# Assignment of PSUM banks to score and exponential units in the attention schedule, with a third bank for some exponentials

A Trainium2 kernel in raw Bass, reviewed for correctness before it was run.

## The reference

~~~python
import numpy as np
import jax
import jax.numpy as jnp
def _softmax(x, axis=-1):
    return jax.nn.softmax(x, axis=axis)
def _gelu(x):
    return jax.nn.gelu(x, approximate=True)
def _silu(x):
    return jax.nn.silu(x)
def _sigmoid(x):
    return jax.nn.sigmoid(x)
def _layernorm(x, axis=-1, eps=1e-05):
    m = jnp.mean(x, axis=axis, keepdims=True)
    v = jnp.var(x, axis=axis, keepdims=True)
    return (x - m) / jnp.sqrt(v + eps)
def _scatter_add(tgt, idx, src, axis=0):
    return tgt.at[idx].add(src)
def _segment_sum(src, seg, n):
    return jax.ops.segment_sum(src, seg, n)
kernel_name = 'mk_pixart_resid_d1_seqx_r4_c5c29e'
def setup_inputs(seed: int=0):
    np.random.seed(seed)
    _w = jnp.asarray
    def _rec_inputs():
        import jax
        import jax.numpy as jnp
        _rk = jax.random.key(seed)
        x = -0.0002928 + 1 * jax.random.normal(jax.random.fold_in(_rk, 1), (8, 256, 512), jnp.float32)
        _lenS = 256 - jax.random.randint(jax.random.fold_in(_rk, 7), (8,), 0, max(1, 256 // 4) + 1, jnp.int32)
        _lenS2 = 256 - jax.random.randint(jax.random.fold_in(_rk, 8), (8,), 0, max(1, 256 // 4) + 1, jnp.int32)
        _ctx_2048P = jax.random.normal(jax.random.fold_in(_rk, 11), (8, 16, 512), jnp.float32)
        _ctx_2048c = jax.random.dirichlet(jax.random.fold_in(_rk, 511), 0.3 * jnp.ones((16,), jnp.float32), (8, 256))
        _ctx_2048t = jnp.einsum('bsk,bkd->bsd', _ctx_2048c, _ctx_2048P)
        _ctx_2048t = _ctx_2048t * jax.lax.rsqrt(jnp.mean(jnp.square(_ctx_2048t)) + 1e-12) * 0.953939
        ctx_2048 = -1.39393e-06 + 0.999914 * (_ctx_2048t + 0.3 * jax.random.normal(jax.random.fold_in(_rk, 611), (8, 256, 512), jnp.float32))
        itok_B_779_1933 = jax.random.randint(jax.random.fold_in(_rk, 12), (8,), 779, 1934, jnp.int32)
        return (x, ctx_2048, itok_B_779_1933)
    x, ctx_2048, itok_B_779_1933 = _rec_inputs()
    def _L0_xcond_setup():
        import jax, jax.numpy as jnp
        import numpy as np
        NUM_HEADS = 8
        HEAD_DIM = 64
        AVG_K_LENGTH = 20
        SCALE = 1.0 / (HEAD_DIM ** 0.5 * float(np.log(AVG_K_LENGTH)))
        key = jax.random.key(seed)
        k1, k2, k3, k4 = jax.random.split(key, 4)
        B, HD, LQ, LK = (4, NUM_HEADS * HEAD_DIM, 512, 512)
        q = jax.random.normal(k1, (B, HD, LQ), dtype=jnp.float32)
        k = jax.random.normal(k2, (B, HD, LK), dtype=jnp.float32)
        v = jax.random.normal(k3, (B, HD, LK), dtype=jnp.float32)
        k_length = jax.random.randint(k4, (B,), 128, LK + 1, dtype=jnp.int32)
        return {'q': q, 'k': k, 'v': v, 'k_length': k_length}
    _L0_xcond_all = _L0_xcond_setup()
    _L0_xcond_in = {k: v for k, v in _L0_xcond_all.items() if k in ()}
    del _L0_xcond_all
    def _L0_ffn_setup():
        import jax, jax.numpy as jnp
        import numpy as np
        from jax import lax
        DIM = 512
        E = 8
        K = 2
        RANK = 32
        CAP_FACTOR = 1.25
        def gelu(x):
            return jax.nn.gelu(x, approximate=False)
        def _moe_forward(x, gate_w, w1, b1, w2, b2, wd, wu, sw1, sb1, sw2, sb2, swd, swu):
            B, S, D = x.shape
            T = B * S
            cap = max(1, int(T * CAP_FACTOR / E))
            xt = x.reshape(T, D)
            logits = xt @ gate_w
            probs_full = jax.nn.softmax(logits, axis=-1)
            top_p, top_i = lax.top_k(probs_full, K)
            out = jnp.zeros_like(xt)
            for k in range(K):
                e = top_i[:, k]
                w = top_p[:, k]
                onehot = jax.nn.one_hot(e, E, dtype=jnp.int32)
                pos_all = jnp.cumsum(onehot, axis=0) - 1
                pos = jnp.take_along_axis(pos_all, e[:, None], axis=1)[:, 0]
                keep = pos < cap
                pos_c = jnp.where(keep, pos, cap)
                buf = jnp.zeros((E, cap, D), x.dtype).at[e, pos_c].set(xt * keep[:, None].astype(x.dtype), mode='drop')
                h = gelu(jnp.einsum('ecd,edf->ecf', buf, w1) + b1[:, None, :])
                y = jnp.einsum('ecf,efd->ecd', h, w2) + b2[:, None, :]
                a = jnp.einsum('ecr,erd->ecd', gelu(jnp.einsum('ecd,edr->ecr', buf, wd)), wu)
                y = y + a
                tok = y[e, jnp.minimum(pos_c, cap - 1)]
                out = out + tok * keep[:, None].astype(x.dtype) * w[:, None]
            sh = gelu(xt @ sw1 + sb1) @ sw2 + sb2
            sh = sh + gelu(xt @ swd) @ swu
            out = out + 0.2 * sh
            return out.reshape(B, S, D)
        key = jax.random.key(seed)
        ks = jax.random.split(key, 16)
        s = 0.02
        d, h = (DIM, 4 * DIM)
        inp = {'x': jax.random.normal(ks[0], (4, 512, d), dtype=jnp.float32), 'gate_w': jax.random.normal(ks[1], (d, E), dtype=jnp.float32) * s, 'w1': jax.random.normal(ks[2], (E, d, h), dtype=jnp.float32) * s, 'b1': jnp.zeros((E, h), dtype=jnp.float32), 'w2': jax.random.normal(ks[3], (E, h, d), dtype=jnp.float32) * s, 'b2': jnp.zeros((E, d), dtype=jnp.float32), 'wd': jax.random.normal(ks[4], (E, d, RANK), dtype=jnp.float32) * s, 'wu': jax.random.normal(ks[5], (E, RANK, d), dtype=jnp.float32) * s, 'sw1': jax.random.normal(ks[6], (d, h), dtype=jnp.float32) * s, 'sb1': jnp.zeros((h,), dtype=jnp.float32), 'sw2': jax.random.normal(ks[7], (h, d), dtype=jnp.float32) * s, 'sb2': jnp.zeros((d,), dtype=jnp.float32), 'swd': jax.random.normal(ks[8], (d, RANK), dtype=jnp.float32) * s, 'swu': jax.random.normal(ks[9], (RANK, d), dtype=jnp.float32) * s}
        return inp
    _L0_ffn_all = _L0_ffn_setup()
    _L0_ffn_in = {k: v for k, v in _L0_ffn_all.items() if k in ('gate_w', 'w1', 'b1', 'w2', 'b2', 'wd', 'wu', 'sw1', 'sb1', 'sw2', 'sb2', 'swd', 'swu')}
    del _L0_ffn_all
    return {'x': x, 'ctx_2048': ctx_2048, 'itok_B_779_1933': itok_B_779_1933, 'L0_ffn_gate_w': _L0_ffn_in['gate_w'], 'L0_ffn_w1': _L0_ffn_in['w1'], 'L0_ffn_b1': _L0_ffn_in['b1'], 'L0_ffn_w2': _L0_ffn_in['w2'], 'L0_ffn_b2': _L0_ffn_in['b2'], 'L0_ffn_wd': _L0_ffn_in['wd'], 'L0_ffn_wu': _L0_ffn_in['wu'], 'L0_ffn_sw1': _L0_ffn_in['sw1'], 'L0_ffn_sb1': _L0_ffn_in['sb1'], 'L0_ffn_sw2': _L0_ffn_in['sw2'], 'L0_ffn_sb2': _L0_ffn_in['sb2'], 'L0_ffn_swd': _L0_ffn_in['swd'], 'L0_ffn_swu': _L0_ffn_in['swu']}
def reference(x, ctx_2048, itok_B_779_1933, L0_ffn_gate_w, L0_ffn_w1, L0_ffn_b1, L0_ffn_w2, L0_ffn_b2, L0_ffn_wd, L0_ffn_wu, L0_ffn_sw1, L0_ffn_sb1, L0_ffn_sw2, L0_ffn_sb2, L0_ffn_swd, L0_ffn_swu):
    import jax
    import jax.numpy as jnp
    def _L0_xcond_ref(q, k, v, k_length):
        import jax, jax.numpy as jnp
        import numpy as np
        NUM_HEADS = 8
        HEAD_DIM = 64
        AVG_K_LENGTH = 20
        SCALE = 1.0 / (HEAD_DIM ** 0.5 * float(np.log(AVG_K_LENGTH)))
        b, hd, lq = q.shape
        lk = k.shape[-1]
        d = hd // NUM_HEADS
        qh = q.reshape(b, NUM_HEADS, d, lq)
        kh = k.reshape(b, NUM_HEADS, d, lk)
        vh = v.reshape(b, NUM_HEADS, d, lk)
        s = SCALE * jnp.log(k_length.astype(jnp.float32))[:, None, None, None]
        attn = jnp.einsum('bhdq,bhdk->bhqk', qh, kh)
        attn = jax.nn.softmax(s * attn, axis=-1)
        out = jnp.einsum('bhqk,bhdk->bhdq', attn, vh)
        return out.reshape(b, hd, lq)
    def _L0_ffn_ref(x, gate_w, w1, b1, w2, b2, wd, wu, sw1, sb1, sw2, sb2, swd, swu):
        import jax, jax.numpy as jnp
        import numpy as np
        from jax import lax
        DIM = 512
        E = 8
        K = 2
        RANK = 32
        CAP_FACTOR = 1.25
        def gelu(x):
            return jax.nn.gelu(x, approximate=False)
        def _moe_forward(x, gate_w, w1, b1, w2, b2, wd, wu, sw1, sb1, sw2, sb2, swd, swu):
            B, S, D = x.shape
            T = B * S
            cap = max(1, int(T * CAP_FACTOR / E))
            xt = x.reshape(T, D)
            logits = xt @ gate_w
            probs_full = jax.nn.softmax(logits, axis=-1)
            top_p, top_i = lax.top_k(probs_full, K)
            out = jnp.zeros_like(xt)
            for k in range(K):
                e = top_i[:, k]
                w = top_p[:, k]
                onehot = jax.nn.one_hot(e, E, dtype=jnp.int32)
                pos_all = jnp.cumsum(onehot, axis=0) - 1
                pos = jnp.take_along_axis(pos_all, e[:, None], axis=1)[:, 0]
                keep = pos < cap
                pos_c = jnp.where(keep, pos, cap)
                buf = jnp.zeros((E, cap, D), x.dtype).at[e, pos_c].set(xt * keep[:, None].astype(x.dtype), mode='drop')
                h = gelu(jnp.einsum('ecd,edf->ecf', buf, w1) + b1[:, None, :])
                y = jnp.einsum('ecf,efd->ecd', h, w2) + b2[:, None, :]
                a = jnp.einsum('ecr,erd->ecd', gelu(jnp.einsum('ecd,edr->ecr', buf, wd)), wu)
                y = y + a
                tok = y[e, jnp.minimum(pos_c, cap - 1)]
                out = out + tok * keep[:, None].astype(x.dtype) * w[:, None]
            sh = gelu(xt @ sw1 + sb1) @ sw2 + sb2
            sh = sh + gelu(xt @ swd) @ swu
            out = out + 0.2 * sh
            return out.reshape(B, S, D)
        return _moe_forward(x, gate_w, w1, b1, w2, b2, wd, wu, sw1, sb1, sw2, sb2, swd, swu)
    x = x + _L0_xcond_ref(_layernorm(x, axis=-1), ctx_2048, ctx_2048, itok_B_779_1933)
    x = x + _L0_ffn_ref(_layernorm(x, axis=-1), L0_ffn_gate_w, L0_ffn_w1, L0_ffn_b1, L0_ffn_w2, L0_ffn_b2, L0_ffn_wd, L0_ffn_wu, L0_ffn_sw1, L0_ffn_sb1, L0_ffn_sw2, L0_ffn_sb2, L0_ffn_swd, L0_ffn_swu)
    return x
_drawn_inputs = setup_inputs
def setup_inputs(seed=0):
    import zlib
    import numpy as np
    out = dict(_drawn_inputs(seed))
    spreads = {'L0_ffn_b1': (0.0, 0.734),
     'L0_ffn_b2': (0.0, 0.387),
     'L0_ffn_sb1': (0.0, 0.8),
     'L0_ffn_sb2': (0.0, 0.545)}
    factors = {'L0_ffn_wd': 8.0, 'L0_ffn_wu': 8.0, 'L0_ffn_swd': 8.0, 'L0_ffn_swu': 8.0}
    for name, (base, spread) in spreads.items():
        noise = np.random.default_rng([zlib.crc32(name.encode()), seed]).standard_normal(out[name].shape)
        drawn = base * np.exp(spread * noise) if base else spread * noise
        out[name] = jnp.asarray(drawn.astype(out[name].dtype))
    for name, factor in factors.items():
        out[name] = (out[name] * factor).astype(out[name].dtype)
    return out
~~~

## The kernel before

This version passed the check below.

Parts that the change does not touch are left out, as marked.

~~~python
from contextlib import ExitStack
import concourse.bass as bass
from concourse import mybir
import itertools
import numpy as np
F32 = mybir.dt.float32
BF16 = mybir.dt.bfloat16
I32 = mybir.dt.int32
U16 = mybir.dt.uint16
ALU = mybir.AluOpType
ACT = mybir.ActivationFunctionType
X_AXIS = mybir.AxisListType.X
P = 128
B, C, L = 8, 256, 512
T, D = B * C, L
HEADS, HD = 8, 32
GROUPS = T // P
GH = P // HD
QT = L // P
UNITS = GH * QT
SCALE = 1.0 / (64 ** 0.5 * float(np.log(20)))
EPS = 1e-5
E, TOPK, RANK = 8, 2, 32
F = 4 * D
CAP = int(T * 1.25 / E)
SLOTS = TOPK * CAP
CH = SLOTS // P
KB, FB = D // P, F // P
PASS = 256
FIRST = [0, *range(1, GROUPS, PASS // P), GROUPS]
PASSES = len(FIRST) - 1
DROPPED = 1 << 14
STACK = 6
WIDE = RANK * 3
RANK_TILES = P // RANK
RANK_COLS = SLOTS // RANK_TILES
NX, NS = 4, 4
NPH = 8
NST = 3
WINDOWS = GROUPS // 2
SUMMED = [2, *range(4, GROUPS)]
EARLY = 8
LATE = 8
PREP = 3
AHEAD = 10
ONES = 3
PARTS = [0, 10, 14, GROUPS]
MOST = max(b - a for a, b in zip(PARTS, PARTS[1:]))
ROWS = T + SLOTS
TURNS = [(1, 2), (2, 2), (3, 12)]
# ... lines 51 to 57 left out
def work_order():
    plan = []
    def add(*unit):
        plan.append(unit)
    def prepare(g, pause=4):
        for name, gaps in (("stats", 1), ("aggr", 1), ("rstd", pause), ("norm", 1), ("x_hi", 2), ("x_lo", 1), ("c_lo", 1), ("bounce", 1)):
# ... lines 64 to 103 left out
    def max_rows(g):
        add("rows", g)
        for h in range(GH):
            yield
            add("row", g, h)
    def scores(first, last):
        for n in range(first, last):
            g, i = divmod(n, UNITS)
            add("score", g, i % GH * QT + i // GH if g == 0 else i)
            yield
    def shared_up(p):
# ... lines 115 to 135 left out
    def scatter(part):
        for g in range(PARTS[part], PARTS[part + 1]):
            for k in range(TOPK):
                add("scatter", g, k)
                for _ in range(1 if part == len(PARTS) - 2 else 2):
                    yield
    def one_of(streams, n=1):
# ... lines 143 to 149 left out
    def exponentials_and_down(w):
        downs = [shared_down(w - 1, c) for c in range(len(groups_of(w - 1)))]
        last = w == WINDOWS - 1
        for k, g in enumerate((2 * w, 2 * w + 1)):
            score, rows = iter(()), max_rows(g + 1)
            if k == 1:
# ... lines 156 to 158 left out
            else:
                side = left_over[:]
                if not last:
                    side.append(prepare(g + 3, 2))
                score = scores((g + 1) * UNITS + UNITS - LATE, (g + 2) * UNITS)
            for i in range(UNITS):
                if g in SUMMED and i % 2 and i > GH:
                    sums.append((g * UNITS + i, (g, i // GH, i % GH // 2)))
                add("exp", g, i)
                if i >= (UNITS - EARLY if k else 2):
                    next(score, None)
                if k == 0:
                    if i == LATE + 2:
                        add("parts", g + 1)
                    elif i > LATE + 3:
                        next(rows, None)
                if last and k == 1 and i == 2:
                    add("first_stages")
                if i >= (ONES if k else 5):
                    one_of(side, 1 if k == 0 and i < LATE else 2)
                if not k or not last:
                    one_of(first_part)
# ... lines 181 to 186 left out
                one_of(downs, 2 if k == 0 and i < 2 else 1)
                if i % GH == 2 and (i > GH or k == 1):
                    value_step(*divmod(g * QT + i // GH - 1, QT))
                    if i < GH and g - 1 in SUMMED:
                        add("ones", g - 1)
            for _ in rows if k == 0 else ():
# ... lines 193 to 195 left out
    def up_pass(w):
        a, b = 2 * w, 2 * w + 1
        more = w < WINDOWS - 1
        def next_scores():
            for _ in scores((a + 2) * UNITS + (EARLY if w else AHEAD), (a + 3) * UNITS):
                yield
            add("parts", a + 2)
            for _ in scores((a + 3) * UNITS, (a + 4) * UNITS - LATE):
                yield
        score, rows = (next_scores(), max_rows(a + 2)) if more else (iter(()), iter(()))
# ... lines 206 to 211 left out
        ahead = prepare(a + 4) if a + 4 < GROUPS else iter(())
        for n, _ in enumerate(shared_up(w)):
            next(score, None)
            if n >= PREP:
# ... lines 216 to 258 left out
    def half_step(g, n):
        t, k = divmod(n, GH)
        if k < 2 and t < QT:
            add("values", g, t, k)
# ... lines 263 to 265 left out
    def first_scores():
# ... lines 267 to 278 left out
        score = scores(0, UNITS)
        for i, _ in enumerate(score):
            if i == 1:
                units(1, "norm", "x_hi", "x_lo", "c_lo", "store")
# ... lines 283 to 298 left out
    def first_exponentials():
# ... lines 300 to 305 left out
        for i in range(UNITS):
            add("exp", 0, i)
            next(score, None)
            if i in (3, 7, 11):
                add("w_split", 1 + i // GH)
            elif i > 3:
                low_pieces()
# ... lines 313 to 332 left out
    def second_exponentials():
        score = scores(2 * UNITS, 3 * UNITS)
        for i in range(UNITS):
            add("exp", 1, i)
            if i in (1, 4, 8, 11):
                add("w_split", 4 + (1, 4, 8, 11).index(i))
# ... lines 339 to 399 left out
    def last_downs():
        for p in range(PASSES - 2, PASSES):
            for c in range(len(groups_of(p))):
                yield from shared_down(p, c)
    add("experts")
# ... lines 405 to 438 left out
    add("e_y", E - 1, 0)
    return plan
def first_block(e):
    return 1 if e == E - 1 else 0
def build(nc, x, ctx_in, itok, gate_w, w1, b1, w2, b2, wd, wu, sw1, sb1, sw2, sb2, swd, swu, out):
    stack = ExitStack()
    with stack:
        def sb(name, shape, dt):
            return stack.enter_context(nc.sbuf_tensor(name, shape, dt))
        def sem(name):
            return stack.enter_context(nc.semaphore(name))
# ... lines 450 to 453 left out
        parts_dram = nc.dram_tensor("split_parts", [2, 4, P, L], BF16, kind="Internal").ap()
        xn_rows = nc.dram_tensor("normed_rows", [ROWS, 2 * D], BF16, kind="Internal").ap()
        table = nc.dram_tensor("slot_table", [E * SLOTS, 2], I32, kind="Internal").ap()
# ... lines 457 to 502 left out
        QS, KS = zip(*[[at(f"{n}{i}", [P, GH, L], BF16, 2) for n in ("QS", "KS")] for i in range(NS)])
        VT = [at(f"VT{i}", [P, L], F32, 4) for i in range(2)]
        shh, shl = (hidden[:, k * FB * PASS:(k + 1) * FB * PASS].rearrange("p (f n) -> p f n", n=PASS) for k in range(2))
        last_hh, last_hl = (hidden[:, 2 * FB * PASS + k * FB * P:][:, 0:FB * P].rearrange("p (f n) -> p f n", n=P) for k in range(2))
        late_stage = at("late_stage", [P, 2048], F32, 4)
        hstage = [part[:, k * 8:k * 8 + 8, :].rearrange("p f d -> p (f d)").bitcast(F32) for part in (w2h, w2l) for k in range(2)]
        hstage += [xt_stage[:, :], *(hidden[:, k * FB * PASS:(k + 1) * FB * PASS].bitcast(F32) for k in range(2)), late_stage[:, :]]
        prob = [hidden[:, 2 * FB * PASS + 2 * i * L:][:, 0:2 * L].bitcast(F32) for i in range(NPH)]
        split = [hidden[:, 2 * FB * PASS + (2 * NPH + 4 * i) * L:][:, 0:4 * L].rearrange("p (n l) -> p n l", l=L) for i in range(2)]
        prob_pairs = [hidden[:, 2 * FB * PASS + 4 * i * L:][:, 0:4 * L].bitcast(F32) for i in range(NPH // 2)]
        prob_sum = late_stage
        rowmax = [at(f"rowmax{i}", [P, UNITS], F32, 4) for i in range(2)]
        MS = at("MS", [P, UNITS, HD], BF16, 2)
        rden = at("rden", [P, L], F32, 4)
        rblock = at("rblock", [P, L // HD], F32, 4)
        x2s = [at(f"x2_{i}", [P, L], F32, 4) for i in range(2)]
        x2r = [at(f"x2r{i}", [P, 2, L], BF16, 2) for i in range(2)]
        x2t = at("x2t", [P, KB, P], F32, 4)
        stat = at("stat", [P, 2, 6], F32, 4)
        mv = at("mv", [P, 2, 4], F32, 4)
        scale_i = at("scale_i", [P, B], I32, 4)
        scale_f = at("scale_f", [P, B], F32, 4)
        scales = at("scales", [P, B], F32, 4)
        key, probs = (hf[i][:, 2 * PASS:].rearrange("p (g e) -> p g e", e=E) for i in range(2))
        onehot = at("onehot", [P, GROUPS, TOPK, E], BF16, 2)
        onehotb = onehot[:, :, :, :].rearrange("p g k e -> p g (k e)")
        earlier = b1rows[:, :].bitcast(BF16).rearrange("p (g k) -> p g k", k=TOPK * E)
        chosen = at("chosen", [P, MOST, TOPK * E], F32, 4)
        rank_of_e = at("rank_of_e", [P, E], F32, 4)
        first_slot = at("first_slot", [P, E], F32, 4)
        red = at("red", [P, GROUPS], F32, 4)
        rsum = at("rsum", [P, GROUPS], F32, 4)
        weight = at("weight", [P, GROUPS, TOPK], F32, 4)
        place = at("place", [P, GROUPS, TOPK], F32, 4)
        place0 = at("place0", [P, GROUPS, TOPK], F32, 4)
        keep = at("keep", [P, GROUPS, TOPK], F32, 4)
        slot_of = at("slot_of", [P, GROUPS, TOPK], I32, 4)
        entry = at("entry", [P, GROUPS, TOPK, 2], I32, 4)
        empty = slots[:, :, :, :].rearrange("p e c two -> p (e c) two")
        zrows = cin[0][:, :].bitcast(BF16)
        offset[0] = routing_start
        stage = [at(f"stage{i}", [P, 2048], F32, 4) for i in range(NST)]
        eth = [at(f"eth{i}", [P, KB, SLOTS], BF16, 2) for i in range(2)]
        etl = [at(f"etl{i}", [P, KB, SLOTS], BF16, 2) for i in range(2)]
        yT = at("yT", [P, KB, SLOTS], F32, 4)
        turned_low = nc.alloc_sbuf_tensor_at("turned_low", [P, CH, D], U16, offset=xt_offset)
        turned_rows = (turned_low, at("turned_high", [P, CH, D], U16, 2))
        def y_part(d, a):
            return yT[:, d, :].bitcast(U16)[:, a * SLOTS:(a + 1) * SLOTS]
        last_rows = [stage[c // 4][:, c % 4 * D:c % 4 * D + D] for c in range(CH)]
        offset[0] = gathered_start
        xg = at("xg", [P, CH, 2 * D], BF16, 2)
        PB = stack.enter_context(nc.psum_tensor("banks", [P, 8, 512], F32))
        def bank(i):
            return PB[:, i, :]
        s_pool = sem("s_pool")
        s_dve = sem("s_dve")
        s_act = sem("s_act")
        s_fills = sem("s_fills")
        s_scale = sem("s_scale")
        s_b2 = sem("s_b2")
        s_bias, s_biasc = sem("s_bias"), sem("s_biasc")
        s_small = sem("s_small")
        s_x = [sem(f"s_xin{i}") for i in range(NX)]
        s_c = [sem(f"s_cin{i}") for i in range(2)]
        s_eps, s_rstd, s_eps2, s_rstd2 = (sem(n) for n in ("s_eps", "s_rstd", "s_eps2", "s_rstd2"))
        s_norm, s_xhi, s_xth = sem("s_norm"), sem("s_xhi"), sem("s_xth")
        s_xlo, s_clo, s_khi = sem("s_xlo"), sem("s_clo"), sem("s_khi")
        s_parts, s_first_parts = sem("s_parts"), [sem(f"s_first_parts{i}") for i in range(2)]
        s_stack = [sem(f"s_stack{i}") for i in range(NS)]
        s_vt, s_vtc = sem("s_vt"), sem("s_vtc")
        s_score, s_max, s_ms, s_rows, s_row = (sem(n) for n in ("s_score", "s_max", "s_ms", "s_rows", "s_row"))
        s_st, s_exp = sem("s_st"), sem("s_exp")
        s_sum, s_ones = sem("s_sum"), sem("s_ones")
        s_pv, s_den, s_attn, s_out = (sem(n) for n in ("s_pv", "s_den", "s_attn", "s_out"))
        s_x1st = [sem(f"s_x1st{i}") for i in range(NX)]
        s_x2, s_x2r = sem("s_x2"), sem("s_x2r")
        s_x2st = [sem(f"s_x2st{i}") for i in range(2)]
        s_x2t, s_x2tc, s_gate, s_logit, s_xt = (sem(n) for n in ("s_x2t", "s_x2tc", "s_gate", "s_logit", "s_xt"))
        s_rank, s_low, s_up, s_gelu, s_rgelu = (sem(n) for n in ("s_rank", "s_low", "s_up", "s_gelu", "s_rgelu"))
        s_hha, s_hl = sem("s_hha"), sem("s_hl")
        s_down, s_y = sem("s_down"), sem("s_y")
        s_yst = [sem(f"s_yst{i}") for i in range(3)]
        s_last = sem("s_last")
        s_hstage = [sem(f"s_hstage{i}") for i in range(8)]
        s_stage = [sem(f"s_stage{i}") for i in range(NST)]
        s_whi, s_wlo, s_wlog = sem("s_whi"), sem("s_wlo"), sem("s_wlog")
        s_wd, s_wdc, s_wu, s_wuc, s_rankb = (sem(n) for n in ("s_wd", "s_wdc", "s_wu", "s_wuc", "s_rankb"))
        s_iota, s_fill, s_zero, s_spare = sem("s_iota"), sem("s_fill"), sem("s_zero"), sem("s_spare")
        s_rsub, s_rexp, s_counted, s_place, s_chosen, s_entry = (
            sem(n) for n in ("s_rsub", "s_rexp", "s_counted", "s_place", "s_chosen", "s_entry"))
        s_counts = sem("s_counts")
        s_scatter, s_table, s_others = sem("s_scatter"), sem("s_table"), sem("s_others")
        s_gather = [sem(f"s_gather{c}") for c in range(CH)]
        s_turned = sem("s_turned")
        s_ytc, s_yt = sem("s_ytc"), sem("s_yt")
        s_yturn, s_joined = sem("s_yturn"), sem("s_joined")
        CONSTANTS, FILLS = 9, NS + 3
        plan = work_order()
        nth, kinds = {}, {}
        for unit in plan:
            kinds[unit[0]] = kinds.get(unit[0], 0) + 1
            nth[unit] = kinds[unit[0]]
        score_bank, score_before, in_bank, last_first, taken = {}, {}, {}, {}, [0, 0]
        for unit in plan:
            if unit[0] in ("score", "exp"):
                _, g, i = unit
                w = g // 2
                first = w == 0 or (unit[0] == "score" and g == 2 and i < AHEAD)
                if unit[0] == "score" and i < EARLY and g % 2 == 0 and g > 2:
                    score_bank[unit] = 4 + i % 2
                    if i >= 2:
                        score_before[unit] = ("score", g, i - 2)
                elif unit[0] == "score" and i >= UNITS - LATE and g % 2 and g > 1:
                    score_bank[unit] = 2 + i % 2
                    if i >= UNITS - LATE + 2:
                        score_before[unit] = ("score", g, i - 2)
                else:
                    ring = (0, 6, 1, 7) if first else (0, 1)
                    b = ring[taken[first] % len(ring)]
                    taken[first] += 1
                    score_bank[unit] = b
                    score_before[unit] = in_bank.get(b)
                    in_bank[b] = unit
                    if first:
                        last_first[b] = unit
        shared_bank_of, shared_before, shared_unit, turn_bank, had, ring_turn = {}, {}, [], {}, {}, 0
        for unit in plan:
            if unit == ("place", 0):
                first_place = len(shared_unit)
            if (unit[0] in ("rank", "up") or (unit[0] == "down" and unit[3] == 0)
                    or (unit[0] == "turn" and unit[1] and unit[1] % 2 == 0)):
                wider = unit[0] == "up" and unit[1] >= PASSES - 2 and (unit[1] == PASSES - 1 or unit[2] >= 2)
                ring = (6, 7, 0, 1) if wider else (6, 7)
                b = ring[ring_turn % len(ring)]
                ring_turn += 1
                shared_bank_of[unit[:3]], shared_before[unit[:3]] = b, had.get(b)
                had[b] = unit[:3]
                shared_unit.append(unit[:3])
            if unit[0] == "turn":
                turn_bank[unit[1]] = shared_bank_of.get(unit, 5)
        exps_by = {unit: sum(u[0] == "exp" for u in plan[:n]) for n, unit in enumerate(plan) if unit[0] == "scatter"}
        lows_by_fills = sum(unit[0] == "w_lo" for unit in plan[:plan.index(("fills", 1))])
        def place_bank(part):
            return (shared_bank_of[shared_unit[first_place]], 2, 5)[part]
        def sum_no(g, t, j):
            return 6 * SUMMED.index(g) + 2 * max(t - 1, 0) + j + 1
        def up_no(p, fb):
            return p * FB + fb + 1
        def e_up_no(e, fb):
            return PASSES * FB + e * FB + fb + 1
        def down_no(p):
            return FIRST[p + 1]
        def e_down_no(e, d):
            return GROUPS + e * KB + d + 1
        def e_y_no(e, c):
            return GROUPS + e * CH + c + 1
        def yst_before(n, r):
            return 16 * ((n - r + 2) // 3)
        def low_no(e):
            return PASSES + e + 1
        def split_no(j):
            return 8 + j + 1
        def sync_program(sp):
            dma = nc.sync.dma_start
            def load_quarter(n):
                e, q = divmod(n, 8)
                src = (w1[e].rearrange("(k p) f -> p k f", p=P)[:, :, q * 512:q * 512 + 512] if q < 4
                       else w2[e].rearrange("(k p) d -> p k d", p=P)[:, (q - 4) * 4:(q - 4) * 4 + 4, :])
                dma(stage[n % NST][:, :].rearrange("p (a w) -> p a w", w=512), src).then_inc(s_stage[n % NST], 16)
            for unit in plan:
                kind = unit[0]
                if kind == "load":
                    g = unit[1]
                    rows = slice(P * g, P * g + P)
                    if g >= NX:
                        sp.wait_ge(s_x2, g - NX + 1)
                        sp.wait_ge(s_x1st[g % NX], 16 * (g // NX))
                    dma(xin[g % NX][:, :], x_rows[rows, :]).then_inc(s_x[g % NX], 16)
                elif kind == "c_load":
                    g = unit[1]
                    rows = slice(P * g, P * g + P)
                    if g >= 2:
                        sp.wait_ge(s_clo, g - 1)
                        sp.wait_ge(s_khi, g - 1)
                        sp.wait_ge(s_vt, g - 1)
                    dma(cin[g % 2][:, :], ctx_rows[rows, :]).then_inc(s_c[g % 2], 16)
                elif kind == "small":
                    dma(scale_i[:, :], itok.rearrange("(a b) -> a b", a=1).partition_broadcast(P).rearrange("p a b -> p (a b)")).then_inc(s_small, 16)
                    dma(gate[:, :, :], gate_w.rearrange("(k p) e -> p k e", p=P)).then_inc(s_small, 16)
                    dma(b1rows[:, :], b1.rearrange("e (c p) -> (e c) p", p=P)).then_inc(s_small, 16)
                    dma(sb1rows[:, :], sb1.rearrange("(c p) -> c p", p=P)).then_inc(s_small, 16)
                    dma(b2f[0:E, :], b2).then_inc(s_small, 16)
                    dma(b2f[E:E + 1, :], sb2.rearrange("(a d) -> a d", a=1)).then_inc(s_small, 16)
                elif kind == "store":
                    g = unit[1]
                    sp.wait_ge(s_xlo, g + 1)
                    sp.wait_ge(s_clo, g + 1)
                    sp.wait_ge(s_khi, g + 1)
                    dma(parts_dram[g].rearrange("a p c -> p a c"), split[g][:, :, :]).then_inc(s_first_parts[g], 16)
                elif kind == "bounce" and unit[1] < 2:
                    g = unit[1]
                    sp.wait_ge(s_first_parts[g], 16)
                    for dst, parts in ((QS[g], (0, 1, 0)), (KS[g], (2, 2, 3))):
                        for k, which in enumerate(parts):
                            dma(dst[HD * k:HD * k + HD, :, :],
                                parts_dram[g, which].rearrange("(h p) c -> p h c", p=HD)).then_inc(s_stack[g], 16)
                elif kind == "bounce":
                    g = unit[1]
                    s = g % NS
                    if g >= NS:
                        sp.wait_ge(s_st, UNITS * (g - NS + 1))
                    sp.wait_ge(s_xlo, g + 1)
                    sp.wait_ge(s_clo, g + 1)
                    sp.wait_ge(s_khi, g + 1)
                    if g >= 2:
                        sp.wait_ge(s_stack[(g - 2) % NS], 16 * STACK * ((g - 2) // NS + 1))
                    dma(parts_dram[g % 2].rearrange("a p c -> p a c"), split[g % 2][:, :, :]).then_inc(s_parts, 16)
                    sp.wait_ge(s_parts, 16 * (g - 1))
                    for dst, parts in ((QS[s], (0, 1, 0)), (KS[s], (2, 2, 3))):
                        for k, which in enumerate(parts):
                            dma(dst[HD * k:HD * k + HD, :, :],
                                parts_dram[g % 2, which].rearrange("(h p) c -> p h c", p=HD)).then_inc(s_stack[s], 16)
# ... lines 726 to 782 left out
                elif kind == "turn_x":
                    _, e, c = unit
                    sp.wait_ge(s_gather[c], 16 * (e + 1))
                    if e >= 2 and c == 0:
                        sp.wait_ge(s_up, e_up_no(e - 2, FB - 1))
                    for a, turned in enumerate((eth[e % 2], etl[e % 2])):
                        dma(turned[:, :, c * P:c * P + P], xg[:, c, a * D:a * D + D], transpose=True).then_inc(s_turned, 16)
                elif kind == "y_turn":
# ... lines 791 to 814 left out
        def pool_program(pool):
# ... lines 816 to 830 left out
            stores = 0
            for unit in plan:
                kind = unit[0]
                if kind == "rstd":
# ... lines 835 to 930 left out
        def act_program(act):
            act.wait_ge(s_pool, CONSTANTS)
            for unit in plan:
                kind = unit[0]
                if kind == "x_hi" and unit[1] != 1 or kind == "k_hi":
# ... lines 936 to 956 left out
                elif kind == "row":
# ... lines 958 to 960 left out
                    ac.activation(QS[g % NS][96:P, h, :], bank(3 if g % 2 else 4)[HD * h:HD * h + HD, :],
                                  ACT.Copy).then_inc(s_row, 1)
                elif kind == "exp":
                    _, g, i = unit
                    n = g * UNITS + i
# ... lines 966 to 968 left out
                    if n >= NPH:
                        act.wait_ge(s_pv, (n - NPH) // GH + 1)
                    was_g, was_i = divmod(n - NPH, UNITS)
                    if was_g in SUMMED:
                        act.wait_ge(s_sum, sum_no(was_g, was_i // GH, was_i % GH // 2))
                    ac.activation(prob[n % NPH], bank(score_bank[unit]), ACT.Exp,
                                  scale=scales[:, g // 2:g // 2 + 1]).then_inc(s_exp, 1)
                elif kind == "turn":
# ... lines 977 to 999 left out
                elif kind == "rank":
# ... lines 1001 to 1004 left out
                    b = shared_bank_of["rank", p]
                    w = P * len(groups_of(p))
                    ac.activation(lowf[:, 0:w], bank(b)[0:WIDE, 0:w], ACT.Gelu).then_inc(s_rgelu, 1)
                elif kind == "up":
# ... lines 1009 to 1015 left out
                    b = shared_bank_of["up", p, fb]
                    w = P * len(groups_of(p))
                    h_out = hf[n % 2][:, n % 4 // 2 * PASS:][:, 0:w]
                    ac.activation(h_out, bank(b)[:, 0:w], ACT.Gelu, bias=sb1cols[:, fb:fb + 1]).then_inc(s_gelu, 1)
# ... lines 1020 to 1108 left out
        def dve_program(dve):
            dve.wait_ge(s_pool, CONSTANTS)
            chain = 0
            def link(issued):
                nonlocal chain
                issued.then_inc(s_dve, 1)
                chain += 1
            for unit in plan:
                kind = unit[0]
                if kind in ("stats", "stats2"):
# ... lines 1119 to 1177 left out
                elif kind == "score":
                    _, g, i = unit
                    dve.wait_ge(s_score, nth[unit])
                    dv.reduce_max(rowmax[g % 2][:, i:i + 1], bank(score_bank[unit]), X_AXIS).then_inc(s_max, 1)
                elif kind == "parts":
                    g = unit[1]
# ... lines 1184 to 1190 left out
                elif kind == "sum":
                    _, g, t, j = unit
                    pairs = slice(2 * j * L, 2 * j * L + 2 * L)
                    dve.wait_ge(s_exp, g * UNITS + t * GH + 2 * j + 2)
                    if t == 1 and j == 0:
                        if g == SUMMED[0]:
# ... lines 1197 to 1280 left out
                elif kind in ("rank", "e_rank"):
# ... lines 1282 to 1286 left out
                    if kind == "rank":
                        w = P * len(groups_of(m))
                        link(dv.tensor_copy(o[0:WIDE, 0:w], lowf[:, 0:w]))
                        dve.wait_ge(s_dve, chain)
# ... lines 1291 to 1297 left out
                elif kind == "up":
                    _, p, fb = unit
                    n = p * FB + fb
                    w = P * len(groups_of(p))
                    h_out = hf[n % 2][:, n % 4 // 2 * PASS:][:, 0:w]
                    if p < PASSES - 1:
# ... lines 1304 to 1307 left out
                    else:
                        dve.wait_ge(s_gelu, n + 1)
                        if fb == 0:
                            dve.wait_ge(s_pv, GROUPS * QT)
                            dve.wait_ge(s_ones, len(SUMMED))
                        link(dv.tensor_copy(last_hh[:, fb, :], h_out))
                        dve.wait_ge(s_dve, chain)
# ... lines 1315 to 1339 left out
                elif kind in ("route", "slot"):
                    part, k = unit[1], unit[2]
                    first, last = PARTS[part:part + 2]
                    n, gs = last - first, slice(first, last)
                    some, keys = probs[:, gs, :], key[:, gs, :]
                    def wide(ap):
                        return ap[:, gs].unsqueeze(2).to_broadcast([P, n, E])
                    def over_groups(ap):
                        return ap.unsqueeze(1).to_broadcast([P, n, E])
                    if kind == "route":
# ... lines 1350 to 1380 left out
                        elif k == 11:
                            dve.wait_ge(s_dve, chain)
                            link(dv.scalar_tensor_tensor(some, onehot[:, gs, 0, :], -2.0, some, ALU.mult, ALU.add))
                        elif k == 18 and first == 0:
                            link(dv.memset(earlier[:, 0, :], 0.0))
                        elif k > 18 and first + k - 19 < last:
                            g = first + k - 19
                            if g:
                                dve.wait_ge(s_dve, chain)
# ... lines 1390 to 1432 left out
        def pe_program(pe):
# ... lines 1434 to 1438 left out
            def shared_bank(unit):
# ... lines 1440 to 1443 left out
                if was is None:
                    if b > 5:
                        was = last_first[b]
                        pe.wait_ge(s_max if was[0] == "score" else s_exp, nth[was])
                    else:
# ... lines 1449 to 1458 left out
            def wait_for_pair(kind, e, k):
# ... lines 1460 to 1467 left out
                else:
                    pe.wait_ge(s_ytc, e * KB + k - FB)
            for unit in plan:
                kind = unit[0]
                if kind == "fills" and unit[1] == 0:
# ... lines 1473 to 1485 left out
                elif kind == "score":
# ... lines 1487 to 1492 left out
                    elif i == 0:
                        pe.wait_ge(s_stack[s], 16 * STACK * (g // NS + 1))
                    if score_bank[unit] == 4 and i == 0 or score_bank[unit] in (2, 3) and i == UNITS - LATE:
                        pe.wait_ge(s_den, g - 1)
                        pe.wait_ge(s_attn, g - 1)
                    was = score_before.get(unit)
                    if was:
                        if was[0] == "score":
# ... lines 1501 to 1503 left out
                    if g == 0:
                        rows = slice(HD * h, HD * h + HD)
                        for k, (q, c) in enumerate(((0, 2), (1, 2), (0, 3))):
                            issued = mm(bank(score_bank[unit]), split[g][rows, q, t * P:t * P + P], split[g][rows, c, :],
                                        start=k == 0, stop=k == 2)
                        issued.then_inc(s_score, 1)
                    else:
                        mm(bank(score_bank[unit]), QS[s][0:96, h, t * P:t * P + P], KS[s][0:96, h, :],
                           start=True, stop=True).then_inc(s_score, 1)
                elif kind == "rows":
# ... lines 1514 to 1522 left out
                    for t in range(QT):
                        for h in range(GH):
                            issued = mm(bank(b)[HD * h:HD * h + HD, t * P:t * P + P], MS[:, h * QT + t, :], identb[:, :],
                                        start=True, stop=True)
                    issued.then_inc(s_rows, 1)
                elif kind == "exp":
                    _, g, i = unit
                    t, h = divmod(i, GH)
                    s = g % NS
                    if i == 0 and g < NS:
# ... lines 1533 to 1535 left out
                    if t == 0:
                        pe.wait_ge(s_row, GH * g + h + 1)
                    was = score_before[unit]
                    if was[0] == "score":
                        pe.wait_ge(s_max, nth[was])
                    else:
                        pe.wait_ge(s_exp, nth[was])
                    mm(bank(score_bank[unit]), KS[s][:, h, t * P:t * P + P], QS[s][:, h, :], start=True, stop=True).then_inc(s_st, 1)
                elif kind == "values":
                    _, g, t, k = unit
                    n0 = g * UNITS + t * GH
                    b_out, b_sum = (2, 3) if g % 2 else (4, 5)
                    if k == 0 or g in SUMMED:
                        pe.wait_ge(s_exp, n0 + GH)
                        if t == 0:
                            pe.wait_ge(s_vtc, g + 1)
                            pe.wait_ge(s_row, GH * (g + 1))
                            if g == 0:
                                pe.wait_ge(s_biasc, 2)
                            elif g % 2 == 0:
                                pe.wait_ge(s_logit, g)
                            if g == GROUPS - 1:
                                pe.wait_ge(s_chosen, 2)
                    for h in range(GH):
                        cols = slice(HD * h, HD * h + HD)
                        issued = mm(bank(b_out if k else b_sum)[cols, :],
# ... lines 1562 to 1565 left out
                elif kind == "ones":
                    g = unit[1]
                    pe.wait_ge(s_sum, sum_no(g, QT - 1, 1))
                    for h in range(GH):
                        issued = mm(bank(3 if g % 2 else 5)[HD * h:HD * h + HD, :], ones_f[:, :], prob_sum[:, h * L:h * L + L],
                                    start=True, stop=True)
# ... lines 1572 to 1595 left out
                elif kind == "rank":
                    p = unit[1]
                    pe.wait_ge(s_xt, FIRST[p + 1])
                    w = P * len(groups_of(p))
                    pe.wait_ge(s_wdc, 1)
                    b = shared_bank(unit)
# ... lines 1602 to 1607 left out
                elif kind == "up":
# ... lines 1609 to 1613 left out
                    f0 = fb * P
                    w = P * len(groups_of(p))
                    n = 0
                    for weights, data in ((w1h, xth[p % 2]), (w1h, xtl[p % 2]), (w1l, xth[p % 2])):
# ... lines 1618 to 1621 left out
                elif kind == "down":
# ... lines 1623 to 1635 left out
                    hi, lo = (shh, shl) if p < PASSES - 1 else (last_hh, last_hl)
                    for k, (a, w) in enumerate(((hi, w2h), (hi, w2l), (lo, w2h))):
                        issued = mm(bank(b_down), a[:, fb, cols], w[:, fb, :], start=False, stop=(fb, k) == (FB - 1, 2))
                    if fb == FB - 1:
                        issued.then_inc(s_down, 1)
                elif kind == "place":
                    part = unit[1]
                    first, last = PARTS[part:part + 2]
                    n_all = (last - first) * TOPK * E
                    b = place_bank(part)
                    pe.wait_ge(s_counted, part + 1)
# ... lines 1647 to 1650 left out
                    if part == 2:
# ... lines 1652 to 1654 left out
                        mm(totals, ones[:, :], onehotb[:, GROUPS - 1, :], start=False, stop=True)
                    mm(bank(b)[:, 0:n_all], before[:, :], onehotb[:, first:last, :].rearrange("p g k -> p (g k)"), start=True, stop=False)
                    mm(bank(b)[:, 0:n_all], ones[:, :], earlier[:, first:last, :].rearrange("p g k -> p (g k)"),
                       start=False, stop=True).then_inc(s_place, 1)
                elif kind == "experts":
# ... lines 1660 to 1704 left out
                elif kind == "e_down":
# ... lines 1706 to 1721 left out
                    if d == 0:
                        pe.wait_ge(s_hl, e_up_no(e, fb))
                        if fb % 4 == 0:
                            pe.wait_ge(s_whi, split_no(8 * e + 4 + fb // 4))
                            pe.wait_ge(s_wlo, 8 * e + 4 + fb // 4 + 1)
                    for k, (w, a) in enumerate(((w2h, hh), (w2l, hh), (w2h, hl))):
                        for j in range(TOPK):
                            issued = mm(bank(b0 + j)[:, skips[j]:CAP].shape_from_register(used_cols(e, j)), w[:, fb, rows],
# ... lines 1730 to 1733 left out
                elif kind == "e_last":
                    fb = unit[1]
                    cols = slice(0, P)
                    if fb == 0:
                        mm(bank(6), low[(PASSES + E - 1) % 2][:, cols], wus[:, :], start=True, stop=False)
                    for k, (a, w) in enumerate(((hh, w2h), (hh, w2l), (hl, w2h))):
                        issued = mm(bank(6), a[:, fb, cols], w[:, fb, :], start=False, stop=(fb, k) == (FB - 1, 2))
                    if fb == FB - 1:
# ... lines 1742 to 1768 left out
_INPUTS = ["x", "ctx_2048", "itok_B_779_1933", "L0_ffn_gate_w", "L0_ffn_w1", "L0_ffn_b1", "L0_ffn_w2", "L0_ffn_b2",
           "L0_ffn_wd", "L0_ffn_wu", "L0_ffn_sw1", "L0_ffn_sb1", "L0_ffn_sw2", "L0_ffn_sb2", "L0_ffn_swd", "L0_ffn_swu"]
def kernel(**inputs):
# ... lines 1772 to 1775 left out
    for name in _INPUTS:
        a = np.ascontiguousarray(inputs[name])
        arrays[f"in_{name}"] = a
        args.append(nc.dram_tensor(f"in_{name}", a.shape, mybir.dt.from_np(a.dtype), kind="ExternalInput").ap())
    out = nc.dram_tensor("out_rows", (ROWS, D), F32, kind="ExternalOutput").ap()
# ... lines 1781 to 1784 left out
~~~

## The change

The transposed-score matmuls that feed the exponentials alternate over PSUM banks 0 and 1, so TensorE can run only about two units ahead of ScalarE. The change lends them bank 2 while the odd group's output accumulator does not need it: units 11 to 15 of an even group and units 0 to 3 of the odd group after it. Each unit takes the least recently used bank, and the late odd-group scores in bank 2 are entered in `in_bank` so that the first borrower waits for their row maximum.

~~~diff
--- before.py
+++ after.py
@@ -602,9 +602,10 @@
         nth, kinds = {}, {}
         for unit in plan:
             kinds[unit[0]] = kinds.get(unit[0], 0) + 1
             nth[unit] = kinds[unit[0]]
-        score_bank, score_before, in_bank, last_first, taken = {}, {}, {}, {}, [0, 0]
+        score_bank, score_before, in_bank, last_first, taken = {}, {}, {}, {}, 0
+        order = {unit: n for n, unit in enumerate(plan)}
         for unit in plan:
             if unit[0] in ("score", "exp"):
                 _, g, i = unit
                 w = g // 2
@@ -616,12 +617,18 @@
                 elif unit[0] == "score" and i >= UNITS - LATE and g % 2 and g > 1:
                     score_bank[unit] = 2 + i % 2
                     if i >= UNITS - LATE + 2:
                         score_before[unit] = ("score", g, i - 2)
+                    if score_bank[unit] == 2:
+                        in_bank[2] = unit
                 else:
-                    ring = (0, 6, 1, 7) if first else (0, 1)
-                    b = ring[taken[first] % len(ring)]
-                    taken[first] += 1
+                    if first:
+                        ring = (0, 6, 1, 7)
+                        b = ring[taken % len(ring)]
+                        taken += 1
+                    else:
+                        third = unit[0] == "exp" and (i < GH if g % 2 else i >= UNITS - LATE + 3)
+                        b = min((0, 1, 2) if third else (0, 1), key=lambda b: order.get(in_bank.get(b), -1))
                     score_bank[unit] = b
                     score_before[unit] = in_bank.get(b)
                     in_bank[b] = unit
                     if first:
~~~

## The check

The check is the build for the chip, then a run in the instruction-level simulator with its race detector on. The run must end, and the outputs must be finite and agree with the reference within bounds. The ways it can end:

A. it passes
B. a data race: two accesses to the same memory (SBUF, PSUM or DRAM) that nothing orders, a PSUM bank conflict among them
C. a semaphore race: a wait that different increments can meet, or an increment or clear that is not ordered with a wait and can change what the wait sees
D. deadlock or hang: instructions wait on each other for ever, whether the build finds the cycle, the simulator stops, or the run times out
E. NaN or inf turns up in an output or on the way
F. wrong values: finite, but they differ from the reference by more than the check allows
G. a read of memory that was never written or still holds another tile's data, or an access out of bounds
H. the build refuses the kernel: no space, an operand or instruction that the hardware rules do not allow, or a check of the builder such as low-precision accumulation
I. the chip stops the program with an error

## The review, before the run

**Who uses bank 2.** The visible users are:
- the `values` of odd groups (`b_out, b_sum = (2, 3) if g % 2`)
- the late odd scores (`2 + i % 2`)
- the borrowed exponentials, new in this version
- `place_bank(1)`, from `return (shared_bank_of[...], 2, 5)[part]`

**Late scores to exponentials: safe.** In an even group, `next(score, None)` starts at i = 2. Scores 8 to 15 of the odd group therefore follow exps 2 to 9, and score 14 (bank 2) follows exp 8. The least-recently-used rule gives exps 9 and 10 banks 0 and 1, and exp 11 gets bank 2. Its `was` is ("score", g+1, 14), so PE waits on `s_max` at that score's `nth`. Score (3, 14) precedes exp (2, 11), so `score_before` is never None there.

**Exponentials to odd values: safe.** `values` at t = 0 waits `s_exp` for `n0 + GH`, which covers units 0 to 3 of that group. For g = 3, outside SUMMED, only k = 0 waits, but k = 0 comes first on PE.

**Attention output to the next late scores: safe.** Unit `UNITS - LATE` waits `s_den` and `s_attn` for g-1, which covers group g-2 in banks 2 and 3. The borrowed exps of g-2 were consumed before its values began.

**Banks 0 and 1, deadlock, build.** Every new wait points to an earlier unit of the plan, with the same `nth` counts, so no cycle appears. `order.get(None, -1)` is harmless. The initial ring (0, 6, 1, 7) is unchanged. Late `up` units also take banks 0 and 1; their first wait is in omitted lines, but the last values already wait for all 256 exponentials. Shapes and arithmetic are untouched.

**The least trusted place: `place` part 1.** It writes bank 2 from PE, and DVE reads the result before raising `s_chosen`. The only visible wait that protects that read is in `values`: `if g == GROUPS - 1: pe.wait_ge(s_chosen, 2)`. Part 1 covers groups 10 to 13, so it needs group 13's routing. It must also precede values (15, 0), or PE would wait on its own future. Scores (15, 8..14) have no `s_chosen` wait. So `place` 1 most likely lies after score (15, 14), near i = 8 of group 14, and before i = 6 of group 15. That is the idle interval the change now lends out.

In that interval bank 2 goes to roughly exp (14, 11), (14, 14) and (15, 1). `place` is not entered in `in_bank`, and the exp branch waits only on `s_max` or `s_exp`.
- If `place` 1 precedes a borrower, that exp matmul overwrites bank 2 with no wait on `s_chosen`, while DVE may still read it.
- If `place` 1 follows a borrower, its visible wait is `s_counted`, a DVE count that does not say ScalarE has read the exponential.

Suppose `place` comes at i = 14 of group 14. Exp (14, 14) has just written bank 2, PE has waited only through about exp (14, 11), and `place` then overwrites the scores. Just after exp (15, 1) the same holds. Only from exp (15, 4) on, which waits for exp (15, 2), is the last borrower known to be read; that leaves i = 4 to 6 as a safe position.

The routing generator and four lines after `s_counted` are not shown. However, `if not k or not last: one_of(first_part)` stops pulling that stream in the last group, which suggests routing falls during group 14. The Trainium skill's "PSUM — Partial Sum Buffer" page requires a bank shared by two engines to be guarded by semaphore. Here the old guard covers values only. The race detector should report this before wrong slots reach the output.

Chances: A 32, B 58, C 1, D 3, E 1, F 3, G 1, H 1, I 0.

Forecast: B

## The result

The version failed with a data race.

~~~text
PsumBankConflict: PSUM bank conflict (core 0): PE WRITE(banks) and the earlier Activation READ(banks) both use PSUM bank 2, partitions 0-31, and nothing orders them: the earlier instruction is Activation instruction #629 and engine PE is only synchronized with Activation instructions through #625. Two engines may not access one 2048-byte PSUM bank within the same 32-partition quadrant at the same time, reads included and whether or not their bytes overlap (here partitions 0-127 on Activation and 0-127 on PE): the bank is one single-ported RAM per partition and the hardware does not arbitrate. On trn2 the NEFF runs to completion and NRT reports TRAINIUM_NC_ERROR_TYPE_PSUM_COLLISION (NRT_EXEC_COMPLETED_WITH_ERR, code 1004), a colliding read can return corrupted data and a colliding Activation or DVE write is mostly dropped; measured for every pairing of a PE write, an Activation read or write and a DVE read or write in one block, clean across quadrants and across banks. Order the two with a semaphore wait, or put them on different banks. (neuron-cc's scheduler fences such pairs, in a pass concourse does not run; Tile serializes the accesses to each PSUM bank.)
Prior Instruction I-3549 : ACT Activation wait:S[s_sum]>=68 out=[dt.float32@hidden_set+7168:[[10240, 128], [1, 512]]] in=[dt.float32@banks_set+1024:[[4096, 128], [1, 512]], 0, dt.float32@scales_86_set+7:[[8, 128], [1, 1]], 0] func=ActivationFunctionType.Exp  update:S[s_exp]++1
Current Instruction I-11985 :  PE Matmult wait:S[s_max]>=256 out=[dt.float32@banks_set+1024:[[4096, 128], [1, 64]]] in=[dt.bfloat16@onehot_87_set+160:[[256, 128], [1, 64]], dt.bfloat16@before_set:[[128, 128], [1, 128]]] start_tensor_calc=True stop_tensor_calc=False tile_size=(128, 128) tile_position=(0, 0) 
~~~

## The repair

A later version passed the same check. Against the failing version:

~~~diff
--- before.py
+++ after.py
@@ -620,19 +620,19 @@
                         score_before[unit] = ("score", g, i - 2)
                     if score_bank[unit] == 2:
                         in_bank[2] = unit
                 else:
                     if first:
                         ring = (0, 6, 1, 7)
                         b = ring[taken % len(ring)]
                         taken += 1
                     else:
-                        third = unit[0] == "exp" and (i < GH if g % 2 else i >= UNITS - LATE + 3)
+                        third = unit[0] == "exp" and g < GROUPS - 2 and (i < GH if g % 2 else i >= UNITS - LATE + 3)
                         b = min((0, 1, 2) if third else (0, 1), key=lambda b: order.get(in_bank.get(b), -1))
                     score_bank[unit] = b
                     score_before[unit] = in_bank.get(b)
                     in_bank[b] = unit
                     if first:
                         last_first[b] = unit
         shared_bank_of, shared_before, shared_unit, turn_bank, had, ring_turn = {}, {}, [], {}, {}, 0
         for unit in plan:
             if unit == ("place", 0):
~~~

## Why

**The two instructions.** The message can be decoded from the printed lines.

- The PE matmul writes 64 columns at offset 1024 of `banks`. With 512 fp32 per bank that is bank 2.
- It multiplies `before` with `onehot` from element 160. `PARTS = [0, 10, 14, GROUPS]` gives part 1 a width of (14 - 10) · 2 · 8 = 64 and a start of 10 · 16 = 160. So this is `place` part 1, which `place_bank` puts in bank 2.
- The Activation instruction uses `scales` column 7, so g is 14 or 15.
- Its output lies at fp32 offset 7168 of `hidden`. `prob` starts at 2 · 16 · 256 / 2 = 4096 and each entry is 512 wide, so it is entry 6, and i is 6 or 14.
- Its wait is `s_sum` >= 68. `sum_no(14, 1, 1)` is 6 · 11 + 0 + 1 + 1 = 68, for the unit eight places back, (14, 6). The instruction is therefore exp (14, 14).

**Why exp (14, 14) is in bank 2.** For an even group `third` is true from i = 16 - 8 + 3 = 11. Score (15, 14) enters `in_bank[2]` just after exp 8. Exps 9 and 10 take banks 0 and 1, exp 11 takes the older bank 2, exps 12 and 13 take 0 and 1 again, and exp 14 takes bank 2. Before the change, exps of this group used only banks 0 and 1.

**Why nothing orders the two.** The place matmul carries `s_max` >= 256, which is 16 · 16: every score has had its row maximum taken. That covers the earlier last occupant, score (15, 14). It says nothing of `s_exp`, and ScalarE is now the reader of the new last occupant. `place` is not looked up in `in_bank`, so its waits did not follow the new allocation.

PE's own latest knowledge of ScalarE fits this. The matmul for exp (14, 14) waits for exp (14, 11), the previous user of bank 2. The ScalarE instructions from exp 12 to exp 14 are the three exps, row (15, 0), which the visible lines of the schedule add after exp 13, and `y` (6, 0), so exp 12 is #625 and exp 14 is #629, as reported. The `y` unit comes from omitted lines. PE reaches exp (14, 12) at the matmul for exp (14, 15), so `place` appears to come after that matmul.

**The repair.** `g < GROUPS - 2` in `third` keeps groups 14 and 15 on banks 0 and 1. The last occupant of bank 2 before `place` is again score (15, 14), which `s_max` >= 256 covers. Earlier borrowers, up to group 13, are behind the existing chain: `values` of group 13 waits `s_exp`, and score (15, 8) waits `s_den` and `s_attn` for 14. The conflicting use is gone, so this is a cure and not a silencing. No other line differs, and the later version passed.

**A second hazard on the same lines.** By the same count exp (15, 1) would also take bank 2. Its visible waits are `s_row` and an `s_exp` wait on exp (14, 14), both ScalarE counts, while the place result may still be being read, by DVE as the review infers (the reading lines are omitted). The visible guard, `s_chosen` >= 2, is on `values` of group 15. This is read from the code and not run, since the check stopped earlier. The repair removes it too.

**Not settled.** The omitted wait lines of `place` are seen only through the wait in the message. Adding an `s_exp` wait to `place`, and an `s_chosen` wait to the borrower after it, might keep the bank for groups 14 and 15, if `s_chosen` can be raised before that borrower runs; not run.

## On a chip

It could do harm on a chip: the Trainium skill's page "PSUM — Partial Sum Buffer" and the tool message both say that a PE write and a ScalarE read that meet in one bank and quadrant raise a collision error (status 1004) and can give the reader wrong data. By the code, a `place` matmul that ran early could also overwrite scores that exp (14, 14) had not yet read. Whether the two would overlap in time on a chip is not shown.

## The review in hindsight

The forecast, B, was right, and so was the place. The deciding step was to list the visible users of bank 2, including `place_bank(1)`, and to notice that "`place` is not entered in `in_bank`, and the exp branch waits only on `s_max` or `s_exp`". The quoted words leave out the `s_row` wait at t = 0; it is another ScalarE count and does not name the reader of the `place` result.

The review then placed `place` 1 between the late scores of group 15 and unit 6 of that group, from the `s_chosen` wait in `values`, counted the borrowers as exp (14, 11), (14, 14) and (15, 1), and took `one_of(first_part)` as support for group 14. Its case "Suppose `place` comes at i = 14 of group 14", with PE "waited only through about exp (14, 11)", is one unit early but names the reported pair: exp (14, 14) is the reader, and PE's knowledge of ScalarE ends four instructions before it.

The message also shows a wait on `s_max` for 256, which sits in no printed line. It names row maxima and not exponentials, so it leaves the argument as it stood.

## What to carry to other kernels

When an allocator gives a PSUM bank to a new kind of user, list every other user of that bank, including those with a fixed bank number outside the allocator's table. For each, check that its waits cover the new last reader, and that the next borrower's waits cover that user's own reader; a wait that covered the old occupant's reader (here DVE through `s_max`) need not cover a new one (ScalarE through `s_exp`). Check the first and last trips separately, because one-off stages may use a bank that is idle in the steady state.
